# A change to a kernel

A Trainium2 kernel in raw Bass. Each change is traced through the code before it is run; then its result is given, and at the end why.

## The inputs

From the reference program:

~~~python
kernel_name = 'mk_macaron_d2_jaxref_r8_79d56a'
~~~

The reference program's inputs, by name, type and shape:

~~~text
L0_attn_x: float32 [16, 256, 128]
L0_attn_Wqkv: float32 [128, 3072]
L0_attn_Wout: float32 [1024, 128]
L0_ffn_router_w: float32 [8, 128]
L0_ffn_w_fc: float32 [8, 512, 128]
L0_ffn_w_proj: float32 [8, 128, 512]
L0_ffn_shared_fc: float32 [512, 128]
L0_ffn_shared_proj: float32 [128, 512]
L1_attn_Wq: float32 [128, 128]
L1_attn_bq: float32 [128]
L1_attn_Wk: float32 [128, 32]
L1_attn_bk: float32 [32]
L1_attn_Wv: float32 [128, 32]
L1_attn_bv: float32 [32]
L1_attn_Wo: float32 [128, 128]
L1_attn_bo: float32 [128]
L1_ffn_centroids: float32 [64, 128]
L1_ffn_expert_biases: float32 [64]
L1_ffn_Ws_up: float32 [128, 64]
L1_ffn_Ws_down: float32 [64, 128]
L1_ffn_W_up: float32 [64, 128, 64]
L1_ffn_W_down: float32 [64, 64, 128]
~~~

## The kernel

This version passes the check below. Parts that the changes do not touch are left out, as marked.

~~~python
from contextlib import ExitStack
import concourse.bass as bass
from concourse import mybir
ALU = mybir.AluOpType
ACT = mybir.ActivationFunctionType
F32 = mybir.dt.float32
F32R = mybir.dt.float32r
BF16 = mybir.dt.bfloat16
U32 = mybir.dt.uint32
AX_X = mybir.AxisListType.X
P = 128
D = 128
TILES = 32
GT = 4
GROUPS = TILES // GT
BT = 2
BATCHES = TILES // BT
N = GT * P
E0, FF0 = 8, 512
E1, FF1, TOPK1 = 64, 64, 8
NC0 = (E0 + 1) * FF0 // P
SH0 = FF0 // P
# ... lines 23 to 25 left out
WINDOW = 64
UPB = 3
LAG = 5
RING = 6
HR = 6
RR = 3
EPS = 1e-5
MASKED = -1e30
PIECE = 768
PHASES = ("F0", "A0", "F0", "F1", "A1", "F1")
ITEMS = {"F0": GROUPS, "F1": GROUPS, "A0": BATCHES, "A1": BATCHES}
class Signal:
    def __init__(self, sem, **per):
        self.sem, self.per = sem, per
    def at(self, ph, it, k):
        base = sum(self.per.get(q, 0) * ITEMS[q] for q in PHASES[:ph])
        return it * self.per.get(PHASES[ph], 0) + (base + k)
    def past(self, ph, it, k):
        return not isinstance(it, int) or it * self.per[PHASES[ph]] + k > 0
POOL_LO = (5, 8, 11, 14, 16, 18, 20, 22, 24, 28)
class Attention:
    def __init__(self, kind, heads_a_chunk, dh, jobs):
        self.kind, self.heads_a_chunk, self.dh = kind, heads_a_chunk, dh
        self.rows = P // heads_a_chunk
        self.chunks = HEADS // heads_a_chunk
        self.group = 2 * heads_a_chunk
        self.scale = dh ** -0.5
        self.jobs = jobs
        assert len(jobs) % 2 == 0
    def before(self, item, index):
        back = 0
        while item >= -1:
            index -= 2
            if index < 0:
                index += len(self.jobs)
                back += 1
                item = {3: 2, 2: 1, 1: 1, 0: -1, -1: -2}[item]
                if item == -2:
                    return None
            _, name, number = self.jobs[index]
            if (item not in (-1, 0) or name in NEXT) and (item < 2 or name not in NEXT):
                return back, name, number
HEADS = 16
NEXT = ("XT", "QK", "V")
A0 = Attention("A0", 2, DH0, [
    (3, "XT", 0), (5, "QK", 0), (7, "Y", 0), (7, "QK", 1), (8, "QK", 2), (9, "QK", 3), (10, "V", 0),
    (11, "QK", 4), (11, "V", 1), (12, "QK", 5), (13, "QK", 6), (13, "V", 2), (14, "QK", 7), (15, "V", 3)])
A1 = Attention("A1", 4, DH1, [
    (3, "XT", 0), (5, "QK", 0), (7, "Y", 0), (8, "QK", 1), (10, "QK", 2), (11, "QK", 3), (13, "V", 0), (14, "V", 1)])
TURN_LAG = 4
PV_LAG = 5
O_LAG = 6
PR = 8
def late(u, lag, it, par, first):
    h = u - lag
    if 0 <= h < HEADS:
        return it, par, h
    if h < 0 and not first:
        return it - 1, 1 - par, h + HEADS
    return None
def steps(last):
    return range(HEADS + (O_LAG if last else 0))
def build(nc, x_in, w0_in, router_in, wqkv_in, wout_in, w1_in, cent_in, bias1_in, const_in, sel_in,
          wa1_in, bqk1_in, wo1_in, brow1_in, out):
    with ExitStack() as ctx:
        def sem(name):
            return ctx.enter_context(nc.semaphore(name))
        at = {"byte": 0}
        def place(name, shape, dt, region=None):
            size = 4 if dt in (F32, F32R, U32) else 2
            for n in shape[1:]:
                size *= n
            size = (size + 31) // 32 * 32
            where = region if region is not None else at
            t = nc.alloc_sbuf_tensor_at(name, shape, dt, offset=where["byte"])
            where["byte"] += size
            assert where["byte"] <= where.get("end", 224 * 1024), name
            return t
        A_START, A_SIZE = 1280, NC0 * 256 * 4 * 2
        B_START, B_SIZE = A_START + A_SIZE, NC1 * 256 * 4 * 2 + 4096
        at["byte"] = B_START + B_SIZE
        def region_a():
            return {"byte": A_START, "end": A_START + A_SIZE}
        def region_b():
            return {"byte": B_START, "end": B_START + B_SIZE}
# ... lines 111 to 134 left out
        def ffn_scratch(tag, r):
            return {
                "r": place("r" + tag, [P, RR, N], F32, r),
                "h": place("h" + tag, [P, HR, N], F32, r),
                "hhi": place("hhi" + tag, [P, RING, N], F32R, r),
                "hlo": place("hlo" + tag, [P, RING, N], F32R, r),
            }
# ... lines 142 to 157 left out
        ra = region_a()
# ... lines 159 to 169 left out
        e_w = place("e_w", [P, GT, E1], F32, ra)
        e_s = place("e_s", [P, 4, GT], F32, ra)
        e_cw = place("e_cw", [P, GT, E1], F32, ra)
        e_r1 = place("e_r1", [P, GT, E1], F32, ra)
        e_r2 = place("e_r2", [P, GT, E1], F32, ra)
        parts = place("parts", [P, GT, 2, 3, 32], BF16, ra)
        rb = region_b()
        wqkv_hi = place("wqkv_hi", [P, 3 * HEADS * DH0], F32R, rb)
        wqkv_lo = place("wqkv_lo", [P, 3 * HEADS * DH0], F32R, rb)
        wout = place("wout", [P, 8, D], F32, rb)
        ra = dict(after_consts)
        wa1_hi = place("wa1_hi", [P, 1024 + P], F32R, ra)
        wa1_lo = place("wa1_lo", [P, 1024 + P], F32R, ra)
        wo1 = place("wo1", [P, KV1, D], F32, ra)
        brow1 = place("brow1", [1, P + D + P], F32, ra)
        bqk1 = place("bqk1", [P, 16], F32, ra)
        lo_row = place("lo_row", [P, 4], F32, ra)
        qk_t = place("qk_t", [P, 2, 2, 256], F32, ra)
        qk_h = place("qk_h", [P, 2, 2, 256], F32R, ra)
        qk1 = place("qk1", [P, 2, 4, 2, 256], F32R, ra)
        v1 = place("v1", [P, 2, BT, P], F32, ra)
        ot1 = place("ot1", [P, 4, 256], F32, ra)
        MASKEDS = {"A0": place("masked0", [P, 2, 320], F32, rb), "A1": place("masked1", [P, 2, 320], F32, ra)}
        PTS = {"A0": place("pt0", [P, 4, 384], F32), "A1": place("pt1", [P, 4, 384], F32, ra)}
        PROBS = {"A0": place("probs0", [P, PR, 384], F32, rb), "A1": place("probs1", [P, PR, 384], F32, ra)}
        negmax = place("negmax", [P, PR, BT], F32)
        sums = place("sums", [P, PR, BT], F32)
        rsums = place("rsums", [P, PR, BT], F32)
        v0 = place("v0", [P, 2, BT, HEADS * DH0], F32, rb)
        ot0 = place("ot0", [P, 8, 256], F32, rb)
        qk0 = place("qk0", [P, 2, 8, 2, 256], F32)
        QK = {"A0": qk0, "A1": qk1}
        OT = {"A0": ot0, "A1": ot1}
        bank = [ctx.enter_context(nc.psum_tensor(f"bank{i}", [P, 512], F32)) for i in range(8)]
        MISC = 6
        def acc_bank(par):
            return bank[3 + 4 * par]
# ... lines 207 to 220 left out
        carried = sem("carried")
        def carry(eng):
            eng.sem_inc(carried, 1)
        var_ready = Signal(sem("var_ready"), F0=1, F1=1, A0=1, A1=1)
# ... lines 225 to 229 left out
        xt_lo = Signal(sem("xt_lo"), F0=1, F1=1, A0=1, A1=1)
# ... lines 231 to 244 left out
        def wait_lo(eng, ph, it, c):
            nch = NC0 if PHASES[ph] == "F0" else NC1
            if c < 0:
                it, c = it - 1, c + nch
            if isinstance(it, int) and it < 0:
                return
            if PHASES[ph] == "F1" and c in POOL_LO:
                eng.wait_ge(lo_pool.sem, lo_pool.at(ph, it, POOL_LO.index(c) + 1))
            else:
                others = sum(q < c for q in POOL_LO) if PHASES[ph] == "F1" else 0
                eng.wait_ge(lo_ready.sem, lo_ready.at(ph, it, c + 1 - others))
        down_done = Signal(sem("down_done"), F0=NC0, F1=NC1)
        xe_ready = Signal(sem("xe_ready"), F0=E0)
        xe_turned = Signal(sem("xe_turned"), F0=E0)
        xe_hi = Signal(sem("xe_hi"), F0=E0)
        xe_lo = Signal(sem("xe_lo"), F0=E0)
        cb_done = Signal(sem("cb_done"), F1=NC1 - 1)
        scores = Signal(sem("scores"), A0=HEADS, A1=HEADS)
        masked_ready = Signal(sem("masked_ready"), A0=HEADS, A1=HEADS)
        exp_done = Signal(sem("exp_done"), A0=HEADS, A1=HEADS)
        p_turned = Signal(sem("p_turned"), A0=HEADS, A1=HEADS)
        pt_ready = Signal(sem("pt_ready"), A0=HEADS, A1=HEADS)
        pv_done = Signal(sem("pv_done"), A0=HEADS, A1=HEADS)
        rsum_ready = Signal(sem("rsum_ready"), A0=HEADS, A1=HEADS)
        p_ready = Signal(sem("p_ready"), A0=HEADS, A1=HEADS)
        qk_done = Signal(sem("qk_done"), A0=8, A1=4)
        qk_ready = Signal(sem("qk_ready"), A0=8, A1=4)
        qk_parts = Signal(sem("qk_parts"), A1=4)
        v_done = Signal(sem("v_done"), A0=4, A1=2)
        v_ready = Signal(sem("v_ready"), A0=4, A1=2)
        ot_ready = Signal(sem("ot_ready"), A0=4, A1=2)
        def job_read(a, name):
            return {"XT": xt_lo, "QK": qk_ready if a is A0 else qk_parts, "V": v_ready, "Y": x_added}[name]
        acc_copied = Signal(sem("acc_copied"), F0=1, F1=1)
        y_turned = Signal(sem("y_turned"), F0=1, F1=1)
        y_done = Signal(sem("y_done"), A0=1, A1=1)
        x_added = Signal(sem("x_added"), F0=1, F1=1, A0=1, A1=1)
        pieces = []
        def add_pieces(dram, hi, lo, cols):
            first = len(pieces)
            for c in range(0, cols, PIECE):
                n = min(PIECE, cols - c)
                pieces.append((dram[:, c:c + n], hi[:, c:c + n], lo[:, c:c + n], n))
            return first, len(pieces)
        def flat(t):
            return t[:].rearrange("p c k -> p (c k)")
        P0 = add_pieces(w0_in, flat(w0hi), flat(w0lo), NC0 * 256)
        PA0 = add_pieces(wqkv_in, wqkv_hi[:], wqkv_lo[:], 3 * HEADS * DH0)
        P1 = add_pieces(w1_in, flat(w1hi), flat(w1lo), NC1 * 256)
        PA1 = add_pieces(wa1_in, wa1_hi[:], wa1_lo[:], 1024 + P)
        PIECES = {PHASES.index(kind): p for kind, p in (("F0", P0), ("A0", PA0), ("F1", P1), ("A1", PA1))
                  if kind in PHASES}
        CPP = PIECE // 256
        block = ctx.enter_context(nc.Block())
        def items(eng, ph, item):
            n = ITEMS[PHASES[ph]]
            item(0, 0, True, False)
            with eng.Fori(0, n // 2 - 1) as k:
                item(2 * k + 1, 1, False, False)
                item(2 * k + 2, 0, False, False)
            item(n - 1, 1, False, True)
        def enter(eng, ph):
            if ph:
                eng.wait_ge(phase_done, 4 * ph)
        def leave(eng):
            eng.drain().then_inc(phase_done, 1)
        @block.sync
        def _(sp):
            xv = x_in.rearrange("b (u p) d -> p (b u) d", p=P)
            ov = out.rearrange("b (u p) d -> p (b u) d", p=P)
            sp.dma_start(x[:, 0:GT, :], xv[:, 0:GT, :]).then_inc(dma_x0, 16)
            sp.dma_start(ident[:], const_in[:, 256:384]).then_inc(dma_const, 16)
            sp.dma_start(router[:, 0:8], router_in).then_inc(dma_const, 16)
            sp.dma_start(router[:, 8:72], cent_in).then_inc(dma_const, 16)
            sp.dma_start(mask[:], const_in[:, 384:704]).then_inc(dma_const, 16)
            sp.dma_start(iota8[:], const_in[:, 704:712]).then_inc(dma_const, 16)
            for i, (dram, _, _, n) in enumerate(pieces):
                if i == PA0[0]:
                    sp.wait_ge(phase_done, 4 * PHASES.index("A0"))
                    sp.dma_start(wout[:], wout_in.rearrange("(c p) d -> p c d", p=P)).then_inc(dma_wout, 16)
                if i == P1[0]:
                    sp.wait_ge(phase_done, 4 * PHASES.index("F1"))
                    sp.dma_start(sel[:], sel_in[0:96, 0:2048].rearrange("p (c k) -> p c k", c=16)).then_inc(dma_sel, 16)
                    sp.dma_start(ident_b[:], sel_in[:, 2048:2176]).then_inc(dma_sel, 16)
                    sp.dma_start(e_bias[:], bias1_in.rearrange("(a e) -> a e", a=1).broadcast_to([P, E1])).then_inc(dma_sel, 16)
                if i == PA1[0]:
                    sp.wait_ge(phase_done, 4 * PHASES.index("A1"))
                    sp.dma_start(wo1[:], wo1_in.rearrange("(c p) d -> p c d", p=P)).then_inc(dma_a1, 16)
                    sp.dma_start(bqk1[:], bqk1_in[:, 0:16]).then_inc(dma_a1, 16)
                    sp.dma_start(lo_row[:], bqk1_in[:, 16:20]).then_inc(dma_a1, 16)
                    sp.dma_start(brow1[:], brow1_in).then_inc(dma_a1, 16)
                if i >= 2:
                    sp.wait_ge(w_lo, i - 1)
                sp.dma_start(stage[:, i % 2, 0:n], dram).then_inc(dma_stage[i % 2], 16)
                if i == 1:
                    for g in range(1, GROUPS):
                        sp.dma_start(x[:, GT * g:GT * g + GT, :], xv[:, GT * g:GT * g + GT, :]).then_inc(dma_x, 16)
            for q in range(4):
                sp.wait_ge(x_added.sem, x_added.at(len(PHASES) - 1, 2 * q + 1, 1))
                sp.dma_start(ov[:, 8 * q:8 * q + 8, :], x[:, 8 * q:8 * q + 8, :]).then_inc(dma_out, 16)
            sp.wait_ge(dma_out, 64)
        @block.gpsimd
        def _(pool):
            nc.gpsimd.memset(phalf[:], 0.5).then_inc(consts_made, 1)
            nc.gpsimd.memset(nhalf[:], -0.5).then_inc(consts_made, 1)
            pool.wait_ge(consts_made, 2)
            def piece_hi(i):
                _, hi, _, n = pieces[i]
                pool.wait_ge(dma_stage[i % 2], 16 * (i // 2 + 1))
                nc.gpsimd.tensor_scalar(hi, stage[:, i % 2, 0:n], 1.0, 1.0, ALU.mult, ALU.mult).then_inc(w_hi, 1)
            def rstd_of(ph, it, tiles):
                pool.wait_ge(var_ready.sem, var_ready.at(ph, it, 1))
                nc.gpsimd.tensor_tensor(rstd[:, 0:tiles], var[:, 0:tiles], nhalf[:, 0:tiles],
                                        ALU.pow).then_inc(rstd_ready.sem, 1)
            def sqrt_of(ph, it):
                pool.wait_ge(gate_dve.sem, gate_dve.at(ph, it, 14))
                nc.gpsimd.tensor_tensor(g_sq[:].rearrange("p t k -> p (t k)"), g_w[:].rearrange("p t k -> p (t k)"),
                                        phalf[:, 0:8], ALU.pow).then_inc(gate_sqrt.sem, 1)
            def gated_x(ph, it, par, e):
                if e == 0:
                    pool.wait_ge(gate_dve.sem, gate_dve.at(ph, it, gate_dve.per["F0"]))
                if xe_turned.past(ph, it, e - 1):
                    pool.wait_ge(xe_turned.sem, xe_turned.at(ph, it, e - 1))
                carry(pool)
                for j in range(GT):
# ... lines 370 to 372 left out
            def f0_item(ph):
                def item(it, par, first, last):
                    for c in range(NC0):
# ... lines 376 to 387 left out
                        s = (par * NC0 + c)
                        pool.wait_ge(h_ready.sem, h_ready.at(ph, it, c + 1))
                        if down_done.past(ph, it, c + 1 - RING):
                            pool.wait_ge(down_done.sem, down_done.at(ph, it, c + 1 - RING))
                        carry(pool)
                        nc.gpsimd.tensor_scalar(f0["hhi"][:, s % RING, :], f0["h"][:, s % HR, :], 1.0, 1.0,
                                                ALU.mult, ALU.mult).then_inc(hi_ready.sem, 1)
                return item
            def f1_item(ph):
                def item(it, par, first, last):
                    if first and ph in PIECES:
                        for i in range(P1[0] + 2, P1[1]):
                            piece_hi(i)
                    for c in range(NC1):
                        if c == 7 and not last:
                            rstd_of(ph, it + 1, GT)
                        if c in POOL_LO:
                            lo_of_pool(ph, it, par, c)
                return item
            def lo_of_pool(ph, it, par, c):
                s = par * NC1 + c
                pool.wait_ge(hi_ready.sem, hi_ready.at(ph, it, c + 1))
                nc.gpsimd.tensor_tensor(f1["hlo"][:, s % RING, :], f1["h"][:, s % HR, :],
                                        f1["hhi"][:, s % RING, :].bitcast(F32), ALU.subtract).then_inc(lo_pool.sem, 1)
            def attention_item(ph):
                def item(it, par, first, last):
                    for u in range(HEADS):
                        if u == 0 and not last:
                            rstd_of(ph, it + 1, BT)
                        norm_of(ph, it, u)
                return item
            def norm_of(ph, it, u):
                pool.wait_ge(rsum_ready.sem, rsum_ready.at(ph, it, u + 1))
                carry(pool)
                for t, keys in enumerate((slice(0, 128), slice(192, 384))):
                    p = PROBS[PHASES[ph]][:, u % PR, keys]
                    ins = nc.gpsimd.tensor_scalar(p, p, rsums[:, u % PR, t:t + 1], 1.0, ALU.mult, ALU.mult)
                ins.then_inc(p_ready.sem, 1)
            for ph, kind in enumerate(PHASES):
                enter(pool, ph)
                if ph in PIECES:
                    piece_hi(PIECES[ph][0])
                    piece_hi(PIECES[ph][0] + 1)
                if kind in ("F0", "F1"):
                    rstd_of(ph, 0, GT)
                    if kind == "F0":
                        sqrt_of(ph, 0)
                    items(pool, ph, f0_item(ph) if kind == "F0" else f1_item(ph))
                else:
                    rstd_of(ph, 0, BT)
                    nc.gpsimd.memset(PROBS[kind][:, :, 128:192], 0.0).then_inc(probs_zeroed, 1)
                    for i in range(PIECES[ph][0] + 2, PIECES[ph][1]):
                        piece_hi(i)
                    items(pool, ph, attention_item(ph))
                leave(pool)
        @block.scalar
        def _(act):
            def xt_hi_of(ph, it, par, tiles):
                n = tiles * P
                act.wait_ge(xn_turned.sem, xn_turned.at(ph, it, 1))
                nc.scalar.activation(xthi[:, par, 0:n], bank[MISC][:, 0:n], ACT.Copy).then_inc(xt_hi.sem, 1)
            def acc_out(ph, it, par):
                act.wait_ge(down_done.sem, down_done.at(ph, it + 1, 0))
                if y_turned.past(ph, it, 0):
                    act.wait_ge(y_turned.sem, y_turned.at(ph, it, 0))
                nc.scalar.activation(acc_sb[:], acc_bank(par)[:], ACT.Copy).then_inc(acc_copied.sem, 1)
            def gate_exp_of(ph, it):
                act.wait_ge(gate_dve.sem, gate_dve.at(ph, it, 2))
                nc.scalar.activation(g_x[:], g_e[:], ACT.Exp).then_inc(gate_exp.sem, 1)
            def gate_sig_of(ph, it):
                act.wait_ge(logits_read.sem, logits_read.at(ph, it, 1))
                nc.scalar.activation(e_sig[:], bank[MISC][:, 0:GT * E1].rearrange("p (t e) -> p t e", t=GT),
                                     ACT.Sigmoid).then_inc(gate_sig.sem, 1)
            def cwt_of(ph, it, par):
                act.wait_ge(cw_turned.sem, cw_turned.at(ph, it, 1))
                nc.scalar.activation(cwt[:, par, :, :].rearrange("p h n -> p (h n)"),
                                     bank[MISC][0:96, :].bitcast(BF16), ACT.Copy).then_inc(cwt_ready.sem, 1)
            def xe_hi_of(ph, it, e):
                act.wait_ge(xe_turned.sem, xe_turned.at(ph, it, e + 1))
                used = SH0 + SH0 * (e - 1)
                if e >= 2:
                    act.wait_ge(up_done.sem, up_done.at(ph, it, used))
                elif up_done.past(ph, it, 0):
                    act.wait_ge(up_done.sem, up_done.at(ph, it, 0) - (1 - e) * SH0)
                nc.scalar.activation(xehi[:, e % 2, :], bank[4 + e % 2][:], ACT.Copy).then_inc(xe_hi.sem, 1)
            def act_of(ph, it, par, c, func, f, nch):
                s = par * nch + c
                act.wait_ge(up_done.sem, up_done.at(ph, it, c + 1))
                if h_ready.past(ph, it, c + 1 - RR):
                    act.wait_ge(h_ready.sem, h_ready.at(ph, it, c + 1 - RR))
                nc.scalar.activation(f["r"][:, s % RR, :], bank[s % UPB][:], func).then_inc(act_done.sem, 1)
            def square_of(ph, it, par, c):
                s = par * NC0 + c
                act.wait_ge(act_done.sem, act_done.at(ph, it, c + 1))
                wait_lo(act, ph, it, c - HR)
                nc.scalar.activation(f0["h"][:, s % HR, :], f0["r"][:, s % RR, :], ACT.Square).then_inc(h_ready.sem, 1)
# ... lines 484 to 503 left out
            def hi_of(ph, it, par, c):
                s = par * NC1 + c
                act.wait_ge(h_ready.sem, h_ready.at(ph, it, c + 1))
                if down_done.past(ph, it, c + 1 - RING):
                    act.wait_ge(down_done.sem, down_done.at(ph, it, c + 1 - RING))
                nc.scalar.activation(f1["hhi"][:, s % RING, :], f1["h"][:, s % HR, :], ACT.Copy).then_inc(hi_ready.sem, 1)
# ... lines 510 to 527 left out
            def exp_of(ph, it, par, u):
                act.wait_ge(masked_ready.sem, masked_ready.at(ph, it, u + 1))
                if p_turned.past(ph, it, u + 1 - PR):
                    act.wait_ge(p_turned.sem, p_turned.at(ph, it, u + 1 - PR))
                for t in range(BT):
                    masked = MASKEDS[PHASES[ph]]
                    src = masked[:, u % 2, 0:128] if t == 0 else masked[:, u % 2, 128:320]
                    dst = PROBS[PHASES[ph]][:, u % PR, slice(0, 128) if t == 0 else slice(192, 384)]
                    ins = nc.scalar.activation(dst, src, ACT.Exp, bias=negmax[:, u % PR, t:t + 1], scale=-1.0,
                                               accum_out=sums[:, u % PR, t:t + 1])
                ins.then_inc(exp_done.sem, 1)
            def job_act(ph, a, it, par, name, i):
                b = bank[6 + [j[1:] for j in a.jobs].index((name, i)) % 2]
                if name == "XT":
                    act.wait_ge(xn_turned.sem, xn_turned.at(ph, it, 1))
                    if v_done.past(ph, it - 1, 0):
                        act.wait_ge(v_done.sem, v_done.at(ph, it - 1, 0))
                        act.wait_ge(qk_done.sem, qk_done.at(ph, it - 1, 0))
                    nc.scalar.activation(xthi[:, par, 0:256], b[:, 0:256], ACT.Copy).then_inc(xt_hi.sem, 1)
                if name == "QK":
                    act.wait_ge(qk_done.sem, qk_done.at(ph, it, i + 1))
                    if a is A0 and scores.past(ph, it - 1, 0):
                        act.wait_ge(scores.sem, scores.at(ph, it - 1, 0))
                    if a is A0:
                        nc.scalar.activation(qk0[:, par, i, :, :].rearrange("p w n -> p (w n)"), b[:],
                                             ACT.Copy).then_inc(qk_ready.sem, 1)
                    else:
                        if qk_ready.past(ph, it, i - 1):
                            act.wait_ge(qk_ready.sem, qk_ready.at(ph, it, i - 1))
                        for w in range(2):
                            src, col = b[:, 256 * w:256 * w + 256], 2 * i + w
                            nc.scalar.activation(qk_h[:, i % 2, w, :], src, ACT.Identity, bias=bqk1[:, col:col + 1])
                            ins = nc.scalar.activation(qk_t[:, i % 2, w, :], src, ACT.Identity,
                                                       bias=bqk1[:, 8 + col:9 + col], scale=lo_row[:, w:w + 1])
                        ins.then_inc(qk_parts.sem, 1)
                if name == "V":
                    act.wait_ge(v_done.sem, v_done.at(ph, it, i + 1))
                    if pv_done.past(ph, it - 1, 0):
                        act.wait_ge(pv_done.sem, pv_done.at(ph, it - 1, 0))
                    if a is A0:
                        half, t = divmod(i, 2)
                        nc.scalar.activation(v0[:, par, t, 512 * half:512 * half + 512], b[:], ACT.Copy).then_inc(v_ready.sem, 1)
                    else:
                        nc.scalar.activation(v1[:, par, i, :], b[:, 0:P], ACT.Copy).then_inc(v_ready.sem, 1)
            def o_out(ph, a, it, k):
                act.wait_ge(pv_done.sem, pv_done.at(ph, it, a.group * (k + 1)))
                if k == 0 and y_done.past(ph, it, 0):
                    act.wait_ge(y_done.sem, y_done.at(ph, it, 0))
                nc.scalar.activation(OT[a.kind][:, 2 * k:2 * k + 2, :].rearrange("p c n -> p (c n)"),
                                     bank[4 + k % 2][:], ACT.Copy).then_inc(ot_ready.sem, 1)
            def attention_item(ph, a):
                def item(it, par, first, last):
                    for u in steps(last):
                        if u < HEADS:
                            exp_of(ph, it, par, u)
                        out_of = late(u, O_LAG, it, par, first)
                        if out_of and (out_of[2] + 1) % a.group == 0:
                            o_out(ph, a, out_of[0], out_of[2] // a.group)
                        for step, name, i in a.jobs:
                            if step == u and name in NEXT and not last:
                                job_act(ph, a, it + 1, 1 - par, name, i)
                return item
            for ph, kind in enumerate(PHASES):
                enter(act, ph)
                if kind in ("A0", "A1"):
                    a = A0 if kind == "A0" else A1
                    if a is A1:
                        act.wait_ge(dma_a1, 64)
                    for _, name, i in a.jobs:
# ... lines 597 to 609 left out
        def _(dve):
            def piece_lo(i):
                _, hi, lo, n = pieces[i]
                dve.wait_ge(w_hi, i + 1)
                nc.vector.tensor_tensor(lo, stage[:, i % 2, 0:n], hi.bitcast(F32), ALU.subtract).then_inc(w_lo, 1)
            def stats_of(ph, it, tiles, step):
                if step == 0:
                    for j in range(tiles):
# ... lines 618 to 628 left out
            def xn_of(ph, it, par, tiles):
                dve.wait_ge(rstd_ready.sem, rstd_ready.at(ph, it, 1))
                for j in range(tiles):
                    ins = nc.vector.tensor_scalar(xn[:, par, j, :], x[:, bass.ds(it * tiles + j, 1), :].rearrange("p a d -> p (a d)"),
                                                  mv[:, j, 0:1], rstd[:, j:j + 1], ALU.subtract, ALU.mult)
                ins.then_inc(xn_ready.sem, 1)
            def xt_lo_of(ph, it, par, tiles, b=None):
                n = tiles * P
                b = bank[MISC] if b is None else b
                dve.wait_ge(xt_hi.sem, xt_hi.at(ph, it, 1))
                nc.vector.tensor_tensor(xtlo[:, par, 0:n], b[:, 0:n], xthi[:, par, 0:n].bitcast(F32),
                                        ALU.subtract).then_inc(xt_lo.sem, 1)
            def x_add(ph, it):
                dve.wait_ge(y_turned.sem, y_turned.at(ph, it, 1))
                xs = x[:, bass.ds(it * GT, GT), :].rearrange("p t d -> p (t d)")
                nc.vector.scalar_tensor_tensor(out=xs, in0=bank[MISC][:], scalar=0.5, in1=xs,
                                               op0=ALU.mult, op1=ALU.add).then_inc(x_added.sem, 1)
            def bc(ap, n):
                return ap.unsqueeze(2).broadcast_to([P, GT, n])
            def gate0(ph, it, par, k):
# ... lines 649 to 655 left out
                if k > 1:
                    dve.wait_ge(step.sem, step.at(ph, it, k - 1))
                lg = bank[MISC][:, 0:GT * E0].rearrange("p (t e) -> p t e", t=GT)
                top, total, inv, den, denc, dinv = (g_s[:, i, :] for i in range(6))
# ... lines 660 to 699 left out
                if k == 2:
                    ins.then_inc(logits_read.sem, 1)
                    ins = nc.vector.tensor_copy(g_s[:, 7, :], top)
                ins.then_inc(step.sem, 1 if k < 17 else 6)
            def gate1(ph, it, par, k):
                step = gate_dve
# ... lines 706 to 709 left out
                if k > 1:
                    dve.wait_ge(step.sem, step.at(ph, it, k - 1))
                lg = bank[MISC][:, 0:GT * E1].rearrange("p (t e) -> p t e", t=GT)
                total, guard, inv = (e_s[:, i, :] for i in range(3))
                def halves(t):
                    return t[:].rearrange("p t (h e) -> p t h e", h=2)
# ... lines 716 to 748 left out
                elif k == 4:
                    ins = nc.vector.tensor_copy(e_s[:, 3, :], e_mx[:, :, 7])
                ins.then_inc(step.sem, 1 if k < 14 else 7)
            def xe_lo_of(ph, it, e):
                dve.wait_ge(xe_hi.sem, xe_hi.at(ph, it, e + 1))
                nc.vector.tensor_tensor(xelo[:, e % 2, :], bank[4 + e % 2][:], xehi[:, e % 2, :].bitcast(F32),
                                        ALU.subtract).then_inc(xe_lo.sem, 1)
            def lo_of(ph, it, par, c, f, nch):
                s = par * nch + c
                dve.wait_ge(hi_ready.sem, hi_ready.at(ph, it, c + 1))
                nc.vector.tensor_tensor(f["hlo"][:, s % RING, :], f["h"][:, s % HR, :], f["hhi"][:, s % RING, :].bitcast(F32),
                                        ALU.subtract).then_inc(lo_ready.sem, 1)
# ... lines 761 to 825 left out
            def mask_of(ph, a, it, par, u):
                dve.wait_ge(scores.sem, scores.at(ph, it, u + 1))
                if exp_done.past(ph, it, u - 1):
                    dve.wait_ge(exp_done.sem, exp_done.at(ph, it, u - 1))
                carry(dve)
                for t in range(BT):
                    cols = slice(0, 128) if t == 0 else slice(128, 320)
                    ins = nc.vector.tensor_tensor_reduce(
                        out=MASKEDS[a.kind][:, u % 2, cols], in0=bank[u % 2][:, cols], in1=mask[:, cols], scale=-a.scale,
                        scalar=3e38, op0=ALU.add, op1=ALU.min, accum_out=negmax[:, u % PR, t:t + 1])
                ins.then_inc(masked_ready.sem, 1)
            def pt_of(ph, it, u):
                dve.wait_ge(p_turned.sem, p_turned.at(ph, it, u + 1))
                if pv_done.past(ph, it, u - 3):
                    dve.wait_ge(pv_done.sem, pv_done.at(ph, it, u - 3))
                nc.vector.tensor_copy(PTS[PHASES[ph]][:, u % 4, :], bank[2 + u % 2][:, 0:384]).then_inc(pt_ready.sem, 1)
            def rsum_of(ph, it, u):
                dve.wait_ge(exp_done.sem, exp_done.at(ph, it, u + 1))
                nc.vector.reciprocal(rsums[:, u % PR, :], sums[:, u % PR, :]).then_inc(rsum_ready.sem, 1)
            def qk_of(ph, it, par, i):
                dve.wait_ge(qk_parts.sem, qk_parts.at(ph, it, i + 1))
                if scores.past(ph, it - 1, 0):
                    dve.wait_ge(scores.sem, scores.at(ph, it - 1, 0))
                for w in range(2):
                    ins = nc.vector.scalar_tensor_tensor(
                        out=qk1[:, par, i, w, :], in0=qk_h[:, i % 2, w, :].bitcast(F32), scalar=lo_row[:, 2 + w:3 + w],
                        in1=qk_t[:, i % 2, w, :], op0=ALU.mult, op1=ALU.add)
                ins.then_inc(qk_ready.sem, 1)
            def y_of(ph, a, it):
                b = bank[6 + [j[1] for j in a.jobs].index("Y") % 2]
                dve.wait_ge(y_done.sem, y_done.at(ph, it, 1))
                xs = x[:, bass.ds(it * BT, BT), :].rearrange("p t d -> p (t d)")
                nc.vector.tensor_tensor(xs, b[:, 0:256], xs, ALU.add).then_inc(x_added.sem, 1)
            def attention_item(ph, a):
                xt_bank = bank[6 + [j[1] for j in a.jobs].index("XT") % 2]
                y_step = [j[0] for j in a.jobs if j[1] == "Y"][0]
                def item(it, par, first, last):
                    for u in steps(last):
                        if u < HEADS:
                            mask_of(ph, a, it, par, u)
                        sum_of = late(u, 1, it, par, first)
                        if sum_of:
                            rsum_of(ph, sum_of[0], sum_of[2])
                        turned = late(u, TURN_LAG, it, par, first)
                        if turned:
                            pt_of(ph, turned[0], turned[2])
                        if not last:
                            if u == 0:
                                for step in range(3):
                                    stats_of(ph, it + 1, BT, step)
                            if u == 2:
                                xn_of(ph, it + 1, 1 - par, BT)
                            if u == 4:
                                xt_lo_of(ph, it + 1, 1 - par, BT, xt_bank)
                            for step, name, i in a.jobs:
                                if a is A1 and name == "QK" and step + 1 == u:
                                    qk_of(ph, it + 1, 1 - par, i)
                        if u == y_step + 1 and not first:
                            y_of(ph, a, it - 1)
                    if last:
                        y_of(ph, a, it)
                return item
            dve.wait_ge(dma_const, 80)
            nc.vector.tensor_copy(rthi[:], router[:]).then_inc(router_split, 1)
            dve.wait_ge(router_split, 1)
            nc.vector.tensor_tensor(rtlo[:], router[:], rthi[:].bitcast(F32), ALU.subtract).then_inc(router_split, 1)
            for ph, kind in enumerate(PHASES):
                enter(dve, ph)
                if ph == 0:
                    dve.wait_ge(dma_x0, 16)
                tiles = GT if kind in ("F0", "F1") else BT
                for step in range(3):
                    stats_of(ph, 0, tiles, step)
                xn_of(ph, 0, 0, tiles)
                if kind in ("A0", "A1"):
                    a = A0 if kind == "A0" else A1
                    xt_lo_of(ph, 0, 0, tiles, bank[6 + [j[1] for j in a.jobs].index("XT") % 2])
                else:
                    xt_lo_of(ph, 0, 0, tiles)
# ... lines 905 to 907 left out
                if kind in ("A0", "A1"):
                    for i in range(PIECES[ph][0] + 2, PIECES[ph][1]):
                        piece_lo(i)
                    if a is A1:
                        dve.wait_ge(dma_a1, 64)
                        for i in range(a.chunks):
# ... lines 914 to 926 left out
        def _(pe):
            def three(o, whi, wlo, vhi, vlo, start=True, stop=True):
                nc.tensor.matmul(o, whi, vhi, start=start, stop=False)
                nc.tensor.matmul(o, whi, vlo, start=False, stop=False)
                return nc.tensor.matmul(o, wlo, vhi, start=False, stop=stop)
            def turn_xn(ph, it, par, tiles):
                pe.wait_ge(xn_ready.sem, xn_ready.at(ph, it, 1))
                if x_added.past(ph, it - 1, 0):
                    pe.wait_ge(x_added.sem, x_added.at(ph, it - 1, 0))
                if PHASES[ph] == "F1" and cwt_ready.past(ph, it, 0):
                    pe.wait_ge(cwt_ready.sem, cwt_ready.at(ph, it, 0))
                for j in range(tiles):
                    mm = nc.tensor.transpose(bank[MISC][:, j * P:(j + 1) * P], xn[:, par, j, :], ident[:])
                mm.then_inc(xn_turned.sem, 1)
            def route(ph, it, par, first_col, ne):
                pe.wait_ge(xt_lo.sem, xt_lo.at(ph, it, 1))
                cols = slice(first_col, first_col + ne)
                for j in range(GT):
                    o = bank[MISC][:, j * ne:(j + 1) * ne]
                    tok = slice(j * P, (j + 1) * P)
                    mm = three(o, xthi[:, par, tok], xtlo[:, par, tok], rthi[:, cols], rtlo[:, cols])
                mm.then_inc(logits.sem, 1)
            def turn_xe(ph, it, e):
                pe.wait_ge(xe_ready.sem, xe_ready.at(ph, it, e + 1))
                if xe_lo.past(ph, it, e - 1):
                    pe.wait_ge(xe_lo.sem, xe_lo.at(ph, it, e - 1))
                for j in range(GT):
                    mm = nc.tensor.transpose(bank[4 + e % 2][:, j * P:(j + 1) * P], xe[:, e % 2, j, :], ident[:])
                mm.then_inc(xe_turned.sem, 1)
# ... lines 956 to 964 left out
            def turn_acc(ph, it, prepared):
                pe.wait_ge(acc_copied.sem, acc_copied.at(ph, it, 1))
                pe.wait_ge(logits_read.sem, logits_read.at(ph, prepared, 1))
                if PHASES[ph] == "F1":
                    pe.wait_ge(cwt_ready.sem, cwt_ready.at(ph, prepared, 1))
                for j in range(GT):
                    mm = nc.tensor.transpose(bank[MISC][:, j * P:(j + 1) * P], acc_sb[:, j * P:(j + 1) * P], ident[:])
                mm.then_inc(y_turned.sem, 1)
            def up(ph, it, par, c, nch, whi, wlo, vhi, vlo):
                s = par * nch + c
                if act_done.past(ph, it, c + 1 - UPB):
                    pe.wait_ge(act_done.sem, act_done.at(ph, it, c + 1 - UPB))
                three(bank[s % UPB][:], whi[:, c, 0:128], wlo[:, c, 0:128], vhi, vlo).then_inc(up_done.sem, 1)
            def down(ph, it, par, c, nch, whi, wlo, f):
                s = par * nch + c
                wait_lo(pe, ph, it, c)
                if c == 0 and acc_copied.past(ph, it, -1):
                    pe.wait_ge(acc_copied.sem, acc_copied.at(ph, it, -1))
                three(acc_bank(par)[:], whi[:, c, 128:256], wlo[:, c, 128:256], f["hhi"][:, s % RING, :],
                      f["hlo"][:, s % RING, :], start=(c == 0), stop=(c == nch - 1)).then_inc(down_done.sem, 1)
            def lagged_down(ph, it, par, c, first, nch, whi, wlo, f):
                if c >= LAG:
                    down(ph, it, par, c - LAG, nch, whi, wlo, f)
                elif not first:
                    down(ph, it - 1, 1 - par, nch + c - LAG, nch, whi, wlo, f)
            def tail(ph, it, par, nch, whi, wlo, f):
                if PHASES[ph] == "F1":
                    cb(ph, it, par, nch - 1)
                for c in range(nch - LAG, nch):
                    down(ph, it, par, c, nch, whi, wlo, f)
                turn_acc(ph, it, it)
# ... lines 996 to 1022 left out
            def cb(ph, it, par, c):
                if c == 1:
                    pe.wait_ge(cwt_ready.sem, cwt_ready.at(ph, it, 1))
                if h_ready.past(ph, it, c - 1):
                    pe.wait_ge(h_ready.sem, h_ready.at(ph, it, c - 1))
                half, j = divmod(c - 1, 16)
                nc.tensor.matmul(bank[4 + (c - 1) % 2][:], sel[:, j, :], cwt[:, par, half, :],
                                 start=True, stop=True).then_inc(cb_done.sem, 1)
# ... lines 1031 to 1052 left out
            def job_pe(ph, a, item_kind, it, par, name, i, here):
# ... lines 1054 to 1066 left out
                if name == "QK":
                    if i == 0:
                        pe.wait_ge(xt_lo.sem, xt_lo.at(ph, it, 1))
                    for w in range(2):
                        if a is A0:
# ... lines 1072 to 1101 left out
            def scores_of(ph, a, it, par, u):
                c, r = divmod(u, a.heads_a_chunk)
                if r == 0:
                    pe.wait_ge(qk_ready.sem, qk_ready.at(ph, it, c + 1))
                if masked_ready.past(ph, it, u - 1):
                    pe.wait_ge(masked_ready.sem, masked_ready.at(ph, it, u - 1))
# ... lines 1108 to 1112 left out
            def turn_p(ph, it, u):
                pe.wait_ge(p_ready.sem, p_ready.at(ph, it, u + 1))
                if pt_ready.past(ph, it, u - 1):
                    pe.wait_ge(pt_ready.sem, pt_ready.at(ph, it, u - 1))
                for c in range(3):
                    mm = nc.tensor.transpose(bank[2 + u % 2][:, c * P:(c + 1) * P], PROBS[PHASES[ph]][:, u % PR, c * P:(c + 1) * P], ident[:])
                mm.then_inc(p_turned.sem, 1)
            def pv_of(ph, a, it, par, u):
                k, g = divmod(u, a.group)
                pe.wait_ge(pt_ready.sem, pt_ready.at(ph, it, u + 1))
                if g == 0:
                    pe.wait_ge(v_ready.sem, v_ready.at(ph, it, 2 * (u // 8) + 2 if a is A0 else 2))
                    if ot_ready.past(ph, it, k - 1):
                        pe.wait_ge(ot_ready.sem, ot_ready.at(ph, it, k - 1))
# ... lines 1127 to 1136 left out
            def attention_item(ph, a):
                def item(it, par, first, last):
                    kind = 0 if first else 2 if last else 1
                    for u in steps(last):
                        if u < HEADS:
                            scores_of(ph, a, it, par, u)
                        turned = late(u, TURN_LAG, it, par, first)
                        if turned:
                            turn_p(ph, turned[0], turned[2])
                        summed = late(u, PV_LAG, it, par, first)
                        if summed:
                            pv_of(ph, a, *summed)
                        for step, name, i in a.jobs:
                            if step == u and name in NEXT and not last:
                                job_pe(ph, a, kind, it + 1, 1 - par, name, i, it)
                            if step == u and name not in NEXT and not first:
                                job_pe(ph, a, kind, it - 1, 1 - par, name, i, it)
                    if last:
                        job_pe(ph, a, 3, it, par, "Y", 0, it + 1)
                return item
            pe.wait_ge(router_split, 2)
            for ph, kind in enumerate(PHASES):
                enter(pe, ph)
                if kind in ("A0", "A1"):
# ... lines 1161 to 1163 left out
                    else:
                        pe.wait_ge(dma_a1, 64)
                    pe.wait_ge(probs_zeroed, 1 if a is A0 else 2)
                    for _, name, i in a.jobs:
                        if name in NEXT:
# ... lines 1169 to 1182 left out
def kernel(**inputs):
# ... lines 1184 to 1186 left out
    def f32(name):
        return np.ascontiguousarray(inputs[name])
    def chunks(fc, proj):
        n = fc.shape[0] // P
        up = fc.reshape(n, P, D).transpose(2, 0, 1)
        down = proj.reshape(D, n, P).transpose(2, 1, 0)
        return np.ascontiguousarray(np.concatenate([up, down], axis=2).reshape(P, n * 256))
    fc, proj = f32("L0_ffn_w_fc"), f32("L0_ffn_w_proj")
    w0 = np.concatenate([
        chunks(f32("L0_ffn_shared_fc"), f32("L0_ffn_shared_proj")),
        *[chunks(fc[e], proj[e]) for e in range(E0)]], axis=1)
    up1, down1 = f32("L1_ffn_W_up"), f32("L1_ffn_W_down")
    pad = np.zeros((D, FF1), up1.dtype)
    fc1 = np.concatenate([f32("L1_ffn_Ws_up"), pad, up1.transpose(1, 0, 2).reshape(D, E1 * FF1)], axis=1).T
    proj1 = np.concatenate([f32("L1_ffn_Ws_down"), pad.T, down1.reshape(E1 * FF1, D)], axis=0).T
    w1 = chunks(np.ascontiguousarray(fc1), np.ascontiguousarray(proj1))
    wq, bq = f32("L1_attn_Wq").reshape(D, KV1, 4, 1, DH1), f32("L1_attn_bq").reshape(KV1, 4, 1, DH1)
    wk, bk = f32("L1_attn_Wk").reshape(D, KV1, 1, 1, DH1), f32("L1_attn_bk").reshape(KV1, 1, 1, DH1)
    wa = np.zeros((D, KV1, 2, 4, 4, DH1), np.float32)
    ba = np.zeros((KV1, 2, 4, 4, DH1), np.float32)
    wa[:, :, 0], wa[:, :, 1] = wq, wk
    ba[:, 0], ba[:, 1] = bq, bk
    wv = np.zeros((D, KV1, 32), np.float32)
    wv[:, :, 0:DH1] = f32("L1_attn_Wv").reshape(D, KV1, DH1)
    bv = np.zeros((KV1, 32), np.float32)
    bv[:, 0:DH1] = f32("L1_attn_bv").reshape(KV1, DH1)
    wo = np.zeros((HEADS, 32, D), np.float32)
    wo[:, 0:DH1] = f32("L1_attn_Wo").reshape(HEADS, DH1, D)
    wa1 = np.concatenate([wa.reshape(D, 1024), wv.reshape(D, P)], axis=1)
    is_lo = np.zeros((2, 4, 4, DH1), bool)
    is_lo[0, :, 1::2], is_lo[1, :, 2:4] = True, True
    is_lo = is_lo.reshape(2, P)
    ba = ba.reshape(8, P)
    ba_lo = np.where(np.tile(is_lo, (4, 1)), ba, np.zeros_like(ba))
    bqk1 = np.concatenate([ba, ba_lo, np.where(is_lo, 1, 0), np.where(is_lo, -1, 1)]).astype(np.float32).T.copy()
    brow1 = np.concatenate([np.ones(P, np.float32), f32("L1_attn_bo"), bv.reshape(P)])[None, :]
    const = np.zeros((P, 712), np.float32)
    const[:, 256:384] = np.eye(P)
    q = np.arange(P)[:, None]
    k0 = np.arange(128)[None, :]
    const[:, 384:512] = np.where((k0 <= q) & (k0 > q - WINDOW), 0, MASKED)
    k1 = np.arange(64, 256)[None, :]
    const[:, 512:704] = np.where((k1 <= q + P) & (k1 > q + P - WINDOW), 0, MASKED)
    const[:, 704:712] = np.arange(8)[None, :]
    sel = np.zeros((P, 17, P), np.float32)
    for j in range(16):
        for part in range(3):
            sel[part * 32 + 2 * j, j, 0:64] = 1
            sel[part * 32 + 2 * j + 1, j, 64:128] = 1
    sel[:, 16, :] = np.eye(P)
    import ml_dtypes
    sel = sel.reshape(P, 17 * P).astype(ml_dtypes.bfloat16)
    arrays = {
        "x": f32("L0_attn_x"), "w0": w0, "router": np.ascontiguousarray(f32("L0_ffn_router_w").T),
        "wqkv": f32("L0_attn_Wqkv"), "wout": f32("L0_attn_Wout"), "w1": w1,
        "cent": np.ascontiguousarray(f32("L1_ffn_centroids").T), "bias1": f32("L1_ffn_expert_biases"),
        "const": const, "sel": sel,
        "wa1": wa1, "bqk1": bqk1, "wo1": wo.reshape(HEADS * 32, D), "brow1": brow1,
    }
    nc = bacc.Bacc("TRN2", target_bir_lowering=False, num_devices=1, dynamic_dma_scratch_size=1024)
    aps = [nc.dram_tensor("in_" + n, a.shape, mybir.dt.from_np(a.dtype), kind="ExternalInput").ap()
           for n, a in arrays.items()]
    out = nc.dram_tensor("out_0", arrays["x"].shape, F32, kind="ExternalOutput").ap()
# ... lines 1250 to 1253 left out
~~~

## The check

Each version is built for the chip and then run in the instruction-level simulator with its race detector on. The run must end, and the outputs must be finite and agree with the reference within bounds. A version can fail by a data race, a semaphore race, a deadlock, NaN or inf, wrong values, a read of memory that it has not written, or a refusal by the build. The simulator fills memory that was never written with NaN and refuses most reads of bytes that still belong to an earlier tile.

## Change 1, to the kernel above

~~~diff
--- before.py
+++ after.py
@@ -68,13 +68,14 @@
 HEADS = 16
 NEXT = ("XT", "QK", "V")
 A0 = Attention("A0", 2, DH0, [
-    (3, "XT", 0), (5, "QK", 0), (7, "Y", 0), (7, "QK", 1), (8, "QK", 2), (9, "QK", 3), (10, "V", 0),
+    (3, "XT", 0), (5, "QK", 0), (8, "Y", 0), (8, "QK", 1), (9, "QK", 2), (10, "QK", 3), (10, "V", 0),
     (11, "QK", 4), (11, "V", 1), (12, "QK", 5), (13, "QK", 6), (13, "V", 2), (14, "QK", 7), (15, "V", 3)])
 A1 = Attention("A1", 4, DH1, [
-    (3, "XT", 0), (5, "QK", 0), (7, "Y", 0), (8, "QK", 1), (10, "QK", 2), (11, "QK", 3), (13, "V", 0), (14, "V", 1)])
-TURN_LAG = 4
-PV_LAG = 5
-O_LAG = 6
+    (3, "XT", 0), (5, "QK", 0), (8, "Y", 0), (9, "QK", 1), (11, "QK", 2), (13, "QK", 3), (14, "V", 0), (15, "V", 1)])
+SUM_LAG = 2
+TURN_LAG = 5
+PV_LAG = 7
+O_LAG = 8
 PR = 8
 def late(u, lag, it, par, first):
     h = u - lag
@@ -182,8 +183,9 @@
         wa1_lo = place("wa1_lo", [P, 1024 + P], F32R, ra)
         wo1 = place("wo1", [P, KV1, D], F32, ra)
         brow1 = place("brow1", [1, P + D + P], F32, ra)
-        bqk1 = place("bqk1", [P, 16], F32, ra)
+        bqk1 = place("bqk1", [P, 8], F32, ra)
         lo_row = place("lo_row", [P, 4], F32, ra)
+        qk_v = place("qk_v", [P, 2, 2, 256], F32, ra)
         qk_t = place("qk_t", [P, 2, 2, 256], F32, ra)
         qk_h = place("qk_h", [P, 2, 2, 256], F32R, ra)
         qk1 = place("qk1", [P, 2, 4, 2, 256], F32R, ra)
@@ -269,12 +271,13 @@
         p_ready = Signal(sem("p_ready"), A0=HEADS, A1=HEADS)
         qk_done = Signal(sem("qk_done"), A0=8, A1=4)
         qk_ready = Signal(sem("qk_ready"), A0=8, A1=4)
+        qk_value = Signal(sem("qk_value"), A1=4)
         qk_parts = Signal(sem("qk_parts"), A1=4)
         v_done = Signal(sem("v_done"), A0=4, A1=2)
         v_ready = Signal(sem("v_ready"), A0=4, A1=2)
         ot_ready = Signal(sem("ot_ready"), A0=4, A1=2)
         def job_read(a, name):
-            return {"XT": xt_lo, "QK": qk_ready if a is A0 else qk_parts, "V": v_ready, "Y": x_added}[name]
+            return {"XT": xt_lo, "QK": qk_ready if a is A0 else qk_value, "V": v_ready, "Y": x_added}[name]
         acc_copied = Signal(sem("acc_copied"), F0=1, F1=1)
         y_turned = Signal(sem("y_turned"), F0=1, F1=1)
         y_done = Signal(sem("y_done"), A0=1, A1=1)
@@ -330,8 +333,8 @@
                 if i == PA1[0]:
                     sp.wait_ge(phase_done, 4 * PHASES.index("A1"))
                     sp.dma_start(wo1[:], wo1_in.rearrange("(c p) d -> p c d", p=P)).then_inc(dma_a1, 16)
-                    sp.dma_start(bqk1[:], bqk1_in[:, 0:16]).then_inc(dma_a1, 16)
-                    sp.dma_start(lo_row[:], bqk1_in[:, 16:20]).then_inc(dma_a1, 16)
+                    sp.dma_start(bqk1[:], bqk1_in[:, 0:8]).then_inc(dma_a1, 16)
+                    sp.dma_start(lo_row[:], bqk1_in[:, 8:12]).then_inc(dma_a1, 16)
                     sp.dma_start(brow1[:], brow1_in).then_inc(dma_a1, 16)
                 if i >= 2:
                     sp.wait_ge(w_lo, i - 1)
@@ -415,7 +418,20 @@
                         if u == 0 and not last:
                             rstd_of(ph, it + 1, BT)
                         norm_of(ph, it, u)
+                        for step, name, i in A1.jobs:
+                            if PHASES[ph] == "A1" and name == "QK" and step + 1 == u and not last:
+                                parts_of(ph, it + 1, i)
                 return item
+            def parts_of(ph, it, i):
+                pool.wait_ge(qk_value.sem, qk_value.at(ph, it, i + 1))
+                if qk_ready.past(ph, it, i - 1):
+                    pool.wait_ge(qk_ready.sem, qk_ready.at(ph, it, i - 1))
+                carry(pool)
+                nc.gpsimd.tensor_scalar(qk_h[:, i % 2, :, :], qk_v[:, i % 2, :, :], 1.0, 1.0, ALU.mult, ALU.mult)
+                for w in range(2):
+                    ins = nc.gpsimd.tensor_scalar(qk_t[:, i % 2, w, :], qk_v[:, i % 2, w, :], lo_row[:, w:w + 1], 1.0,
+                                                  ALU.mult, ALU.mult)
+                ins.then_inc(qk_parts.sem, 1)
             def norm_of(ph, it, u):
                 pool.wait_ge(rsum_ready.sem, rsum_ready.at(ph, it, u + 1))
                 carry(pool)
@@ -438,6 +454,10 @@
                     nc.gpsimd.memset(PROBS[kind][:, :, 128:192], 0.0).then_inc(probs_zeroed, 1)
                     for i in range(PIECES[ph][0] + 2, PIECES[ph][1]):
                         piece_hi(i)
+                    if kind == "A1":
+                        pool.wait_ge(dma_a1, 64)
+                        for i in range(A1.chunks):
+                            parts_of(ph, 0, i)
                     items(pool, ph, attention_item(ph))
                 leave(pool)
         @block.scalar
@@ -552,14 +572,12 @@
                         nc.scalar.activation(qk0[:, par, i, :, :].rearrange("p w n -> p (w n)"), b[:],
                                              ACT.Copy).then_inc(qk_ready.sem, 1)
                     else:
-                        if qk_ready.past(ph, it, i - 1):
-                            act.wait_ge(qk_ready.sem, qk_ready.at(ph, it, i - 1))
+                        if qk_parts.past(ph, it, i - 1):
+                            act.wait_ge(qk_parts.sem, qk_parts.at(ph, it, i - 1))
                         for w in range(2):
-                            src, col = b[:, 256 * w:256 * w + 256], 2 * i + w
-                            nc.scalar.activation(qk_h[:, i % 2, w, :], src, ACT.Identity, bias=bqk1[:, col:col + 1])
-                            ins = nc.scalar.activation(qk_t[:, i % 2, w, :], src, ACT.Identity,
-                                                       bias=bqk1[:, 8 + col:9 + col], scale=lo_row[:, w:w + 1])
-                        ins.then_inc(qk_parts.sem, 1)
+                            ins = nc.scalar.activation(qk_v[:, i % 2, w, :], b[:, 256 * w:256 * w + 256], ACT.Identity,
+                                                       bias=bqk1[:, 2 * i + w:2 * i + w + 1])
+                        ins.then_inc(qk_value.sem, 1)
                 if name == "V":
                     act.wait_ge(v_done.sem, v_done.at(ph, it, i + 1))
                     if pv_done.past(ph, it - 1, 0):
@@ -863,7 +881,7 @@
                     for u in steps(last):
                         if u < HEADS:
                             mask_of(ph, a, it, par, u)
-                        sum_of = late(u, 1, it, par, first)
+                        sum_of = late(u, SUM_LAG, it, par, first)
                         if sum_of:
                             rsum_of(ph, sum_of[0], sum_of[2])
                         turned = late(u, TURN_LAG, it, par, first)
@@ -878,7 +896,7 @@
                             if u == 4:
                                 xt_lo_of(ph, it + 1, 1 - par, BT, xt_bank)
                             for step, name, i in a.jobs:
-                                if a is A1 and name == "QK" and step + 1 == u:
+                                if a is A1 and name == "QK" and step + 2 == u:
                                     qk_of(ph, it + 1, 1 - par, i)
                         if u == y_step + 1 and not first:
                             y_of(ph, a, it - 1)
@@ -1217,8 +1235,7 @@
     is_lo[0, :, 1::2], is_lo[1, :, 2:4] = True, True
     is_lo = is_lo.reshape(2, P)
     ba = ba.reshape(8, P)
-    ba_lo = np.where(np.tile(is_lo, (4, 1)), ba, np.zeros_like(ba))
-    bqk1 = np.concatenate([ba, ba_lo, np.where(is_lo, 1, 0), np.where(is_lo, -1, 1)]).astype(np.float32).T.copy()
+    bqk1 = np.concatenate([ba, np.where(is_lo, 1, 0), np.where(is_lo, -1, 1)]).astype(np.float32).T.copy()
     brow1 = np.concatenate([np.ones(P, np.float32), f32("L1_attn_bo"), bv.reshape(P)])[None, :]
     const = np.zeros((P, 712), np.float32)
     const[:, 256:384] = np.eye(P)
~~~

### Trace

1. The hunks, in order.
   - Job tables: Y moves from step 7 to 8. A0 QK1/2/3 move to 8/9/10, and A1 QK1/2/3 to 9/11/13 with V at 14/15. The job order is unchanged, so the banks `6 + index % 2` are unchanged.
   - Lags: new `SUM_LAG = 2`, `TURN_LAG` 4 to 5, `PV_LAG` 5 to 7, `O_LAG` 6 to 8. `PR` stays 8.
   - SBUF: `bqk1` shrinks from 16 to 8 columns, and `qk_v` [P,2,2,256] F32 is added.
   - Semaphores: new `qk_value` (A1=4). `job_read` for an A1 QK now names `qk_value`.
   - Sync queue: `bqk1` is loaded from columns 0:8 and `lo_row` from 8:12.
   - Pool: `parts_of` reads `qk_v`, writes `qk_h` and `qk_t`, and increments `qk_parts`. It is called after `norm_of` at `step + 1 == u`, and four times before the items of A1.
   - ScalarE: A1 QK writes only `qk_v`, waits on `qk_parts` and increments `qk_value`.
   - VectorE: rsum uses lag 2, and `qk_of` moves to `step + 2 == u`.
   - Host: `bqk1` drops `ba_lo`.

2. Host columns. `ba` is 8 rows, plus 2 and 2 from `is_lo`, so the transposed array has 12 columns. 0:8 and 8:12 match it. `lo_row[:, 0:2]` is the low mask and `lo_row[:, 2:4]` its -1/+1 partner. For a low row qk_t = v and qk_h = round(v), giving v - hi. For a high row qk_t = 0, giving hi. Before, scale and `ba_lo` gave the same product, so the values agree.

3. Space. `qk_v` takes 2\*2\*256\*4 = 4096 bytes and `bqk1` frees 32. The start and end of `after_consts` are in left-out lines, so the total cannot be formed.

4. Do the slots hold in A0 with the longer lags?
   - Probs: exp of head u waits `p_turned.at(ph, it, u + 1 - PR)`, so head u-8 has been turned. At u = 10 that is head 2, turned by PE at step 7. This also covers `sums` and `rsums`, since turning head 2 waits on `p_ready`, which waits on `rsum_ready`.
   - `negmax`: mask of head u waits `exp_done.at(..., u - 1)`, so exp of head u-8 has finished.
   - PTS (4 slots): pt of head h waits for pv of head h-4. At step 12 that is h = 7, needing head 3, which PE handled at step 10.
   - Banks 2 and 3: `turn_p` waits `pt_ready.at(..., u - 1)`, so the previous occupant has been copied out.

5. Does A0 stall across items? The last pv of item it-1 is head 15, at step 15+7-16 = 6. Its `o_out` comes at step 7, and Y comes at step 8 with `y_of` on VectorE at step 9. QK2 shares bank 6 with Y and is on PE at step 9, after scores(9) and turn_p(4). Of PE's work at step 9, VectorE at step 9 needs only those before `y_of`. The tail runs `HEADS + O_LAG` = 24 steps, and head 15 leaves at u = 23. The parts of the job waits that are printed show no cycle here.

6. The A1 prologue. Pool finishes its `piece_hi` calls, waits `dma_a1` 64 and runs `parts_of(ph, 0, i)` for four chunks. For i = 2 it needs `qk_ready` at 1, given by VectorE's own prologue loop, whose call is left out. ScalarE for i = 2 needs `qk_parts` at 1. On the printed waits chunk 0 passes ACT, Pool and VectorE in turn, with no backward need. Afterwards `qk_parts` has 4 increments.

7. Operands of the new instructions. Pool reads and writes only SBUF (`qk_v`, `qk_h`, `qk_t`, `lo_row`), and ScalarE reads the PSUM bank. This respects the rule in the Trainium skill's PSUM page that GpSimd cannot touch PSUM. `qk_v` is written under `qk_value` before Pool reads it.

8. A1 item 0, the first trips: can VectorE's `qk_of` for item 1, chunk 0 ever be released? QK0 is at step 5.
   - VectorE meets it at u = 7 (`step + 2 == u`) and waits `qk_parts.at(ph, it + 1, 1)` = 4 + 1 = 5.
   - The fifth increment comes only from Pool's `parts_of(ph, 1, 0)`, at Pool's u = 6 (`step + 1 == u`). That line follows `norm_of(ph, it, u)` with u = 6.
   - `norm_of` at u = 6 waits `rsum_ready.at(ph, it, u + 1)`, which is 7 beyond the phase base: heads 0 to 6 must have their reciprocals.
   - VectorE issues rsum with `late(u, SUM_LAG, it, par, first)`. In the first item u = 0 and 1 give None, u = 2 gives head 0, and u = 7 gives head 5. Increments at that point: 6. Head 6 belongs to u = 8, after the `qk_of` in the same stream.

   So Pool waits for the seventh `rsum_ready`, which VectorE gives at step 8, while VectorE at step 7 waits for the fifth `qk_parts`, which Pool gives after that norm.

9. Can anything break the cycle? `rsum_ready` is incremented in the printed code only by VectorE's `rsum_of`, and `qk_parts` only by Pool's `parts_of`. Each wait sits in program order ahead of the increment the other side needs. Within step 7 VectorE runs rsum of head 5 before `qk_of`, which is already counted. With the old lag of 1, head 6 would have been summed at step 7; the move to lag 2 removes it.

10. A middle item and the other chunks. In a later item, VectorE's u = 0 and 1 handle the previous item's heads 14 and 15, so u = 7 again ends at head 5. For QK1 (step 9), VectorE at 11 has summed through head 9 while Pool at 10 needs head 10. The shortfall is one head each time. The last item makes no next-item jobs, but it is never reached.

11. Remaining places. ScalarE's reuse of `qk_v` slot i % 2 waits `qk_parts` at i-1, which covers chunk i-2. Pool's reuse of `qk_h`/`qk_t` waits `qk_ready` at i-1. Neither shows an unordered access.

12. Weighing. Phases F0, A0, F0 and F1 show nothing that stops them. The space total stays open but has no evidence against it. In the first item of A1, VectorE at step 7 and Pool at step 6 wait on each other on every schedule, whatever the timing. The forecast is a hang there.

Verdict before the run: it deadlocks (chance of passing: 3 in 100).

### Result

The version deadlocked.

~~~text
DeadlockException: Deadlock detected!
simulate(): machine quiescent with 11 timeline(s) still parked — deadlock:
  Core 0: DVE waits for PL, PL waits for DVE.
  The program has branches, so an instruction said to be still to come may never run.
  Core 0: DVE is stuck at I-13603 (TensorScalarPtr, kernel.py:868): qk_parts (Sem154) is 4 and must be >= 5. PL I-2890 (TensorScalarPtr, kernel.py:432) would add 1, but comes 6 instructions after I-2882, where PL is stuck; 11 more instructions would add to it.
  Core 0: PL is stuck at I-2882 (EventSemaphore, just before kernel.py:440): rsum_ready (Sem149) is 262 and must be >= 263. DVE I-13611 (Reciprocal, kernel.py:862) would add 1, but comes 7 instructions after I-13603, where DVE is stuck; 57 more instructions would add to it.
  Core 0: PE is stuck at I-22706 (Matmult, kernel.py:1128): masked_ready (Sem144) is 264 and must be >= 265. DVE I-25886 (ISA, kernel.py:851) would add 1, but comes 6 instructions after I-13603, where DVE is stuck; 55 more instructions would add to it.
  Core 0: ACT is stuck at I-7564 (EventSemaphore, just before kernel.py:556): masked_ready (Sem144) is 264 and must be >= 265. DVE I-25886 (ISA, kernel.py:851) w
~~~

## Trying a fix

Step 8 found it: DVE's `qk_of` lacks `qk_parts` 5 (is 4); Pool's `norm_of` lacks `rsum_ready` 263 (is 262, phase base 256). Calling `parts_of` before that norm frees every chunk; delaying `qk_of` to `step + 3` would drop QK3, at step 16.

~~~diff
--- before.py
+++ after.py
@@ -418,8 +418,8 @@
                         if u == 0 and not last:
                             rstd_of(ph, it + 1, BT)
-                        norm_of(ph, it, u)
                         for step, name, i in A1.jobs:
                             if PHASES[ph] == "A1" and name == "QK" and step + 1 == u and not last:
                                 parts_of(ph, it + 1, i)
+                        norm_of(ph, it, u)
                 return item
             def parts_of(ph, it, i):
~~~

Before `parts_of` at Pool's step + 1, only norms through head `step` remain, and VectorE sums that head at step + 2 ahead of `qk_of`. All four chunks, QK3 at VectorE's step 15 included, then pass. Counts, slots and space are unchanged. The remaining risk is a fault in the rest of A1 that the hang hid, such as an unordered access or a wait in the left-out PE lines; the printed waits show none. Chance of passing: 90 in 100.

The patched version passed the check.

The run confirms that all of A1 completes with `SUM_LAG = 2` and the `step + 2` of `qk_of` kept, and that the space and remaining left-out waits hold; the patched version was not run on a chip. Moving the one `norm_of` call below the loop cures the fault. Pool's norm of head `step + 1` now sits behind the split, and so behind ScalarE's `qk_value` for that chunk. The printed prologue calls no norm and needs no mending.

## Why change 1 failed

The rule is that of in-order streams: a wait placed ahead of an increment must not need anything that the other stream issues behind its own wait for that increment. It comes from the code and the message. Before the change ScalarE gave `qk_parts`, so the wait of `qk_of` did not sit behind Pool's norm of head `step + 1`. A chip would hang as well (not run). The Trainium skill's page on debugging hangs names an unsatisfiable set of semaphore waits as a usual cause.

The trace in hindsight. Steps 8 and 10 decided it and hold: the shortfall is one head at each chunk, and the patched version, which takes one norm out of Pool's way, passes. Step 9 rightly finds no other incrementer in the printed code.

Step 6 rested on VectorE's left-out prologue loop; `qk_parts` at 4, with VectorE already waiting for 5, settles that the prologue completed. The space total left open in step 3 is settled by the build reaching simulation. Step 5 rested partly on the left-out body of `job_pe`; the first run passed A0, which supports it for that phase, and the patched version's pass covers A1.

To carry over. When a lag, a job step or the queue that gives an increment changes on two in-order queues that feed each other, count at each wait of one on the other how many increments each queue has issued, and check that the other queue's wait ahead of its answering increment needs no more than that.
